# Compressed interaction network over embedding lookups with a top MLP

A Trainium2 kernel in raw Bass, and a series of changes to it. Each change is traced through the code, then its result is given.

The batch is taken in chunks of 32 samples: Pool gathers embedding rows, SP stores them to DRAM and reloads them as `rot`, `rest_rot` and the doubled `xrep`. DVE forms pairwise products in units of two tiles, and PE multiplies them by the layer weights into one PSUM bank per layer. Plain units are multiplied in F32 from the ring `z_plain`; split units go through `z_whole`, which ACT rounds into `z_high` and Pool or DVE subtracts into `z_low`, both F32R. ACT evacuates layers 0 and 1 into `h` and `kept01` and layer 2 into `kept2`, DVE sums the kept maps, and a three-layer top network, part of whose first layer is issued earlier, finishes at the end. Each engine has its own program, and only counting semaphores order them across the rings and the alternating chunk halves.

## The inputs

The reference program's inputs, by name, type and shape:

~~~text
dense_ctx: float32 [512, 16]
ids: int32 [512, 32]
tbl_0: float32 [1000, 16]
tbl_1: float32 [12500, 16]
tbl_2: float32 [1250, 16]
tbl_3: float32 [12500, 16]
tbl_4: float32 [12500, 16]
tbl_5: float32 [1000, 16]
tbl_6: float32 [1250, 16]
tbl_7: float32 [1000, 16]
tbl_8: float32 [125000, 16]
tbl_9: float32 [125000, 16]
tbl_10: float32 [12500, 16]
tbl_11: float32 [12500, 16]
tbl_12: float32 [125000, 16]
tbl_13: float32 [1250, 16]
tbl_14: float32 [1250, 16]
tbl_15: float32 [12500, 16]
tbl_16: float32 [125000, 16]
tbl_17: float32 [1250, 16]
tbl_18: float32 [12500, 16]
tbl_19: float32 [12500, 16]
tbl_20: float32 [1250, 16]
tbl_21: float32 [1250, 16]
tbl_22: float32 [1000, 16]
tbl_23: float32 [1000, 16]
tbl_24: float32 [1250, 16]
tbl_25: float32 [12500, 16]
tbl_26: float32 [1000, 16]
tbl_27: float32 [1250, 16]
tbl_28: float32 [125000, 16]
tbl_29: float32 [1000, 16]
tbl_30: float32 [1000, 16]
tbl_31: float32 [12500, 16]
W_top1: float32 [272, 512]
b_top1: float32 [512]
W_top2: float32 [512, 256]
b_top2: float32 [256]
W_top3: float32 [256, 1]
L0_rec_W0: float32 [128, 1024]
L0_rec_b0: float32 [128]
L0_rec_W1: float32 [128, 2048]
L0_rec_b1: float32 [128]
L0_rec_W2: float32 [128, 2048]
L0_rec_b2: float32 [128]
~~~

## The kernel

This version passes the check below.

~~~python
from contextlib import ExitStack
import concourse.bass as bass
from concourse import mybir
F32 = mybir.dt.float32
F32R = mybir.dt.float32r
I32 = mybir.dt.int32
ALU = mybir.AluOpType
ACT = mybir.ActivationFunctionType
AX_X = mybir.AxisListType.X
P = 128
FIELDS = 32
EMB = 16
HALF = 64
COLS = 512
SAMPLES = COLS // EMB
QUARTER = P // FIELDS
LOOKUPS = SAMPLES // QUARTER
PAIR_TILES = FIELDS // 2 // QUARTER
ROWS = FIELDS + FIELDS // 2
REST = 3 * FIELDS
CROSS_TILES = FIELDS * HALF // P
UNIT = 2
UNITS = CROSS_TILES // UNIT
UNITS0 = PAIR_TILES // UNIT
SPLIT = {1: "pool", 2: "pool", 4: "dve", 5: "pool", 6: "dve"}
SPLITS = len(SPLIT)
PLAINS = UNITS - SPLITS
PLAIN_RING = 4
SPLIT_RING = 4
LAG = 2
LOW_LAG = 1
XREP_PARTS = 4
ROT_DMAS = 3
TOP_DMAS = 5
EARLY_TOPS = 3
GATHER_TURNS = ([], [0, 1, 2, 3], [4, 5, 6, 7])
CHUNK_SPLITS = 2 * SPLITS
CHUNK_PLAINS = 2 * PLAINS + UNITS0
assert 2 * CHUNK_SPLITS % SPLIT_RING == 0 and 2 * CHUNK_PLAINS % PLAIN_RING == 0
def fixed(c, value):
    return isinstance(c, int) and c == value
def cin_tower(nc, ids, table, w0a, w0b, w0_rest, w1, w2, biases, dense,
              top1, top1_bias, top2, top2_bias, top3, out):
    chunks = ids.shape[1] // LOOKUPS - 1
    batch = chunks * SAMPLES
    hidden1 = top1.shape[1]
    hidden2 = top2.shape[2]
    tiles1 = hidden1 // P
    tiles2 = hidden2 // P
    assert chunks % 2 == 0 and chunks >= 6 and batch <= COLS
    assert tiles1 == EARLY_TOPS + 1 and tiles2 <= 2
    x0_dram = nc.dram_tensor("x0_rows", (chunks, ROWS, COLS), F32, kind="Internal").ap()
    with ExitStack() as ctx:
        def sb(name, shape, dt=F32):
            return ctx.enter_context(nc.sbuf_tensor(name, shape, dt))
        def bank(name):
            return ctx.enter_context(nc.psum_tensor(name, [P, COLS], F32))
        def sem(name):
            return ctx.enter_context(nc.semaphore(name))
        idx_local = sb("idx_local", [P, (chunks + 1) * LOOKUPS], I32)
        idx_offset = idx_local[:, chunks * LOOKUPS:(chunks + 1) * LOOKUPS]
        idx = sb("idx", [P, 2, LOOKUPS], I32)
        gathered = sb("gathered", [P, 2, LOOKUPS * EMB])
        rot = sb("rot", [P, PAIR_TILES + 1, COLS])
        rest_rot = sb("rest_rot", [FIELDS, 2, COLS])
        xrep = sb("xrep", [P, 2, CROSS_TILES, COLS])
        z_plain = sb("z_plain", [P, PLAIN_RING, UNIT, COLS])
        z_whole = sb("z_whole", [P, SPLIT_RING, UNIT, COLS])
        z_high = sb("z_high", [P, SPLIT_RING, UNIT, COLS], F32R)
        z_low = sb("z_low", [P, SPLIT_RING, UNIT, COLS], F32R)
        rest_whole = sb("rest_whole", [FIELDS, COLS])
        rest_parts = sb("rest_parts", [REST, COLS], F32R)
        kept01 = sb("kept01", [P, 2, COLS])
        kept2 = sb("kept2", [P, COLS])
        w0_sb = sb("w0_sb", [P, PAIR_TILES, P])
        w0b_sb = sb("w0b_sb", [P, PAIR_TILES, P])
        w_sb = [None, sb("w1_sb", [P, CROSS_TILES, P]), sb("w2_sb", [P, CROSS_TILES, P])]
        w_high = [None] + [sb(f"w{i}_high", [P, SPLITS, UNIT, P], F32R) for i in (1, 2)]
        w_low = [None] + [sb(f"w{i}_low", [P, SPLITS, UNIT, P], F32R) for i in (1, 2)]
        w_rest = sb("w_rest", [REST, P])
        w_rest_parts = sb("w_rest_parts", [REST, P], F32R)
        bias_sb = sb("bias_sb", [P, 3])
        sums01 = sb("sums01", [P, batch])
        sums2 = sb("sums2", [P, batch])
        top1_bias_sb = sb("top1_bias_sb", [P, tiles1])
        top2_bias_sb = sb("top2_bias_sb", [P, tiles2])
        top3_sb = sb("top3_sb", [P, tiles2])
        out_sb = sb("out_sb", [1, batch])
        dense_sb = sb("dense_sb", [EMB, batch])
        top1d_sb = sb("top1d_sb", [EMB, hidden1])
        spare = xrep[:, 0, :, :].rearrange("p j n -> p (j n)")
        top1_sb = spare[:, 0:2 * hidden1].rearrange("p (t n) -> p t n", t=2)
        top2_sb = spare[:, 2 * hidden1:2 * hidden1 + tiles1 * hidden2].rearrange("p (t n) -> p t n", t=tiles1)
        hid1 = z_plain[:].rearrange("p r u n -> p (r u) n")[:, 0:tiles1, 0:batch]
        hid2 = z_plain[:].rearrange("p r u n -> p (r u) n")[:, tiles1:tiles1 + tiles2, 0:batch]
        y = [bank("y0"), bank("y1"), bank("y2")]
        h = [bank("h0"), bank("h1")]
        mlp = [bank(f"mlp{i}") for i in range(EARLY_TOPS)] + [h[0]]
        ids_loaded = sem("ids_loaded")
        w0_loaded = sem("w0_loaded")
        w_loaded = [None, sem("w1_loaded"), sem("w2_loaded")]
        bias_loaded = sem("bias_loaded")
        dense_loaded = sem("dense_loaded")
        top_loaded = sem("top_loaded")
        idx_ready = sem("idx_ready")
        pool_steps = sem("pool_steps")
        rows_gathered = [sem("rows_gathered_a"), sem("rows_gathered_b")]
        x0_stored = [sem("x0_stored_a"), sem("x0_stored_b")]
        rot_loaded = sem("rot_loaded")
        xrep_loaded = [[sem(f"xrep_loaded_{'ab'[u]}{q}") for q in range(XREP_PARTS)] for u in range(2)]
        w0_folded = sem("w0_folded")
        w_high_ready = sem("w_high_ready")
        w_low_ready = sem("w_low_ready")
        plain_made = sem("plain_made")
        plain_used = sem("plain_used")
        whole_made = sem("whole_made")
        high_made = sem("high_made")
        low_made = {"dve": sem("low_made_dve"), "pool": sem("low_made_pool")}
        split_used = sem("split_used")
        rest_made = sem("rest_made")
        rest_high = sem("rest_high")
        rest_low = sem("rest_low")
        rest_used = sem("rest_used")
        h_ready = [sem("h0_ready"), sem("h1_ready")]
        kept_ready = [sem("kept0_ready"), sem("kept1_ready"), sem("kept2_ready")]
        kept01_summed = sem("kept01_summed")
        kept2_summed = sem("kept2_summed")
        hid1_acc = sem("hid1_acc")
        hid1_ready = sem("hid1_ready")
        hid2_acc = sem("hid2_acc")
        hid2_ready = sem("hid2_ready")
        score_acc = sem("score_acc")
        score_ready = sem("score_ready")
        out_stored = sem("out_stored")
        def plain0(c, k):
            return k if fixed(c, 0) else UNITS0 + CHUNK_PLAINS * (c - 1) + PLAINS + k
        def plain_number(layer, c, k):
            before = sum(1 for j in range(k) if j not in SPLIT)
            if layer == 2:
                before += PLAINS + (0 if fixed(c, chunks - 1) else UNITS0)
            return UNITS0 + CHUNK_PLAINS * c + before
        def split_number(layer, c, k):
            before = sum(1 for j in range(k) if j in SPLIT) + (SPLITS if layer == 2 else 0)
            return CHUNK_SPLITS * c + before
        def low_number(layer, c, k):
            same = [j for j in SPLIT if SPLIT[j] == SPLIT[k]]
            return 2 * len(same) * c + (len(same) if layer == 2 else 0) + sum(1 for j in same if j < k)
        def plain_slot(layer, u, c, k):
            at = k if layer == 0 and fixed(c, 0) else (
                plain0(u, k) if layer == 0 and u else
                plain0(2, k) if layer == 0 else plain_number(layer, c if fixed(c, chunks - 1) else u, k))
            return at % PLAIN_RING
        def split_slot(layer, u, k):
            return split_number(layer, u, k) % SPLIT_RING
        def over_chunks(eng, pair):
            pair(0, 1, True, False)
            with eng.Fori(1, chunks // 2 - 1) as i:
                pair(2 * i, i + 1, False, False)
            pair(chunks - 2, chunks // 2, False, True)
        block = ctx.enter_context(nc.Block())
        @block.sync
        def _(sp):
            sp.dma_start(idx_local[:], ids).then_inc(ids_loaded, 16)
            sp.dma_start(w0_sb[:], w0a).then_inc(w0_loaded, 16)
            sp.dma_start(w0b_sb[:], w0b).then_inc(w0_loaded, 16)
            for part in range(3):
                sp.dma_start(w_rest[FIELDS * part:FIELDS * (part + 1), :], w0_rest).then_inc(w0_loaded, 16)
            sp.dma_start(bias_sb[:], biases).then_inc(bias_loaded, 16)
            sp.dma_start(w_sb[1][:], w1).then_inc(w_loaded[1], 16)
            sp.dma_start(w_sb[2][:], w2).then_inc(w_loaded[2], 16)
            sp.dma_start(dense_sb[:], dense).then_inc(dense_loaded, 16)
            sp.dma_start(top1d_sb[:], top1[2 * P:2 * P + EMB, :]).then_inc(dense_loaded, 16)
            def store_x0(c, u, n):
                sp.wait_ge(rows_gathered[u], 16 * LOOKUPS * n)
                rows = x0_dram[c].rearrange("f (s n) -> (f s) n", s=QUARTER)
                sp.dma_start(rows[0:P, :], gathered[:, u, :]).then_inc(x0_stored[u], 16)
                sp.dma_start(rows[P:ROWS * QUARTER, :], gathered[0:P // 2, u, :]).then_inc(x0_stored[u], 16)
            def load_rot(c, u, n, start):
                sp.wait_ge(x0_stored[u], 32 * n)
                if not start:
                    sp.wait_ge(rest_made, c)
                    sp.wait_ge(plain_made, plain0(c - 1, UNITS0))
                at = x0_dram[c]
                def window(first_row, *dims):
                    return bass.AP(tensor=at.tensor, offset=at[first_row:first_row + 1, :].offset,
                                   ap=[[COLS * step, count] for step, count in dims] + [[1, COLS]])
                sp.dma_start(rot[:, 0, :], window(0, (1, FIELDS), (0, QUARTER))).then_inc(rot_loaded, 16)
                sp.dma_start(rot[:, 1:1 + PAIR_TILES, :],
                             window(0, (1, FIELDS), (1, QUARTER * PAIR_TILES))).then_inc(rot_loaded, 16)
                sp.dma_start(rest_rot[:], window(0, (1, FIELDS), (FIELDS // 2, 2))).then_inc(rot_loaded, 16)
            def load_xrep(c, u, n, first):
                if not first:
                    sp.wait_ge(plain_made, plain_number(2, c - 2, UNITS))
                    sp.wait_ge(whole_made, split_number(2, c - 2, UNITS))
                per = CROSS_TILES // XREP_PARTS
                for q in range(XREP_PARTS):
                    for half in range(2):
                        win = x0_dram[c][2 * per * q + half:2 * per * q + half + 1, :]
                        src = bass.AP(tensor=win.tensor, offset=win.offset,
                                      ap=[[0, HALF], [2 * COLS, per], [1, COLS]])
                        sp.dma_start(xrep[HALF * half:HALF * (half + 1), u, per * q:per * (q + 1), :],
                                     src).then_inc(xrep_loaded[u][q], 16)
            def pair(c, n, first, last):
                for u in range(2):
                    store_x0(c + u, u, n)
                    load_rot(c + u, u, n, first and u == 0)
                    load_xrep(c + u, u, n, first)
            over_chunks(sp, pair)
            sp.dma_start(top1_bias_sb[:], top1_bias).then_inc(top_loaded, 16)
            sp.dma_start(top2_bias_sb[:], top2_bias).then_inc(top_loaded, 16)
            sp.dma_start(top3_sb[:], top3).then_inc(top_loaded, 16)
            sp.wait_ge(plain_made, plain_number(2, chunks - 2, UNITS))
            sp.wait_ge(whole_made, split_number(2, chunks - 2, UNITS))
            sp.dma_start(top1_sb, top1[0:2 * P, :].rearrange("(t p) n -> p t n", t=2)).then_inc(top_loaded, 16)
            sp.dma_start(top2_sb, top2).then_inc(top_loaded, 16)
            sp.wait_ge(score_ready, 1)
            sp.dma_start(out, out_sb[:]).then_inc(out_stored, 16)
            sp.wait_ge(out_stored, 16)
        def make_rest_low(eng, ns, c):
            eng.wait_ge(rest_high, 3 * c + 1)
            ns.tensor_tensor(out=rest_parts[0:FIELDS, :], in0=rest_whole[:],
                             in1=rest_parts[0:FIELDS, :].bitcast(F32),
                             op=ALU.subtract).then_inc(rest_low, 1)
        def make_low(eng, ns, who, layer, c, u, k):
            slot = split_slot(layer, u, k)
            eng.wait_ge(high_made, split_number(layer, c, k) + 1)
            ns.tensor_tensor(out=z_low[:, slot, :, :], in0=z_whole[:, slot, :, :],
                             in1=z_high[:, slot, :, :].bitcast(F32),
                             op=ALU.subtract).then_inc(low_made[who], 1)
        @block.gpsimd
        def _(pool):
            def begin_gathers(c, u, n):
                if not fixed(n, 0):
                    pool.wait_ge(x0_stored[u], 32 * n)
                    pool.sem_inc(pool_steps, 1)
                pool.wait_ge(ids_loaded, 16)
                nc.gpsimd.tensor_tensor(out=idx[:, u, :],
                                        in0=idx_local[:, bass.ds(c * LOOKUPS, LOOKUPS)],
                                        in1=idx_offset, op=ALU.add).then_inc(idx_ready, 1)
                pool.wait_ge(idx_ready, c + 1)
                pool.sem_inc(pool_steps, 1)
            def gather(u, q):
                nc.gpsimd.indirect_dma_start(
                    out=gathered[:, u, q * EMB:(q + 1) * EMB], out_offset=None, in_=table,
                    in_offset=bass.IndirectOffsetOnAxis(ap=idx[:, u, q:q + 1], axis=0),
                ).then_inc(rows_gathered[u], 16)
            def pair(c0, n, first, last):
                for u in range(2):
                    c = c0 + u
                    if not last:
                        begin_gathers(c + 2, u, n)
                    ahead, between, behind = ([], [], []) if last else GATHER_TURNS
                    for layer in (1, 2):
                        for at, k in enumerate([k for k in sorted(SPLIT) if SPLIT[k] == "pool"]):
                            make_low(pool, nc.gpsimd, "pool", layer, c, u, k)
                            if layer == 1 and at == 0:
                                for q in ahead:
                                    gather(u, q)
                        if layer == 1:
                            for q in between:
                                gather(u, q)
                            if not (last and u == 1):
                                make_rest_low(pool, nc.gpsimd, c + 1)
                            for q in behind:
                                gather(u, q)
            for u in range(2):
                begin_gathers(u, u, 0)
                for q in range(LOOKUPS):
                    gather(u, q)
            make_rest_low(pool, nc.gpsimd, 0)
            over_chunks(pool, pair)
        @block.vector
        def _(dve):
            dve.wait_ge(w0_loaded, 16 * 5)
            nc.vector.tensor_tensor(out=w0_sb[:], in0=w0_sb[:], in1=w0b_sb[:], op=ALU.add).then_inc(w0_folded, 1)
            dve.wait_ge(w_high_ready, 1)
            nc.vector.tensor_tensor(out=w_rest_parts[2 * FIELDS:REST, :], in0=w_rest[2 * FIELDS:REST, :],
                                    in1=w_rest_parts[2 * FIELDS:REST, :].bitcast(F32),
                                    op=ALU.subtract).then_inc(w_low_ready, 1)
            for layer in (1, 2):
                for j, k in enumerate(sorted(SPLIT)):
                    dve.wait_ge(w_high_ready, 1 + (layer - 1) * SPLITS + j + 1)
                    nc.vector.tensor_tensor(out=w_low[layer][:, j, :, :],
                                            in0=w_sb[layer][:, UNIT * k:UNIT * (k + 1), :],
                                            in1=w_high[layer][:, j, :, :].bitcast(F32),
                                            op=ALU.subtract).then_inc(w_low_ready, 1)
            def make_layer0(c, u):
                dve.wait_ge(rot_loaded, 16 * ROT_DMAS * (c + 1))
                if not fixed(c, 0):
                    dve.wait_ge(rest_low, c)
                    dve.wait_ge(rest_high, 3 * c)
                nc.vector.tensor_tensor(out=rest_whole[:], in0=rest_rot[:, 1, :],
                                        in1=rest_rot[:, 0, :], op=ALU.mult).then_inc(rest_made, 1)
                for k in range(UNITS0):
                    if not fixed(c, 0):
                        dve.wait_ge(plain_used, plain0(c, k) - PLAIN_RING + 1)
                    nc.vector.tensor_tensor(
                        out=z_plain[:, plain_slot(0, u, c, k), :, :],
                        in0=rot[:, 1 + UNIT * k:1 + UNIT * (k + 1), :],
                        in1=rot[:, 0:1, :].to_broadcast([P, UNIT, COLS]),
                        op=ALU.mult).then_inc(plain_made, 1)
            def make_unit(layer, c, u, k, start):
                if k in SPLIT:
                    number = split_number(layer, c, k)
                    out, made = z_whole[:, split_slot(layer, u, k), :, :], whole_made
                    if not (start and number < SPLIT_RING):
                        l2, c2, k2 = earlier_split(layer, c, k)
                        dve.wait_ge(low_made[SPLIT[k2]], low_number(l2, c2, k2) + 1)
                else:
                    number = plain_number(layer, c, k)
                    out, made = z_plain[:, plain_slot(layer, u, c, k), :, :], plain_made
                    if not (start and number < PLAIN_RING):
                        dve.wait_ge(plain_used, number - PLAIN_RING + 1)
                nc.vector.tensor_tensor(
                    out=out, in0=xrep[:, u, UNIT * k:UNIT * (k + 1), :],
                    in1=h[layer - 1][:].unsqueeze(1).to_broadcast([P, UNIT, COLS]),
                    op=ALU.mult).then_inc(made, 1)
            def earlier_split(layer, c, k):
                order = [(layer_, k_) for layer_ in (1, 2) for k_ in sorted(SPLIT)]
                at = order.index((layer, k)) - SPLIT_RING
                back = 0
                while at < 0:
                    at += len(order)
                    back += 1
                return order[at][0], c - back, order[at][1]
            def sum_kept(c, u):
                cols = bass.ds(c * SAMPLES, SAMPLES)
                dve.wait_ge(kept_ready[0], c + 1)
                dve.wait_ge(kept_ready[1], c + 1)
                nc.vector.tensor_reduce(out=sums01[:, cols],
                                        in_=kept01[:, u, :].rearrange("p (s e) -> p s e", e=EMB),
                                        axis=AX_X, op=ALU.add).then_inc(kept01_summed, 1)
                dve.wait_ge(kept_ready[2], c + 1)
                nc.vector.tensor_reduce(out=sums2[:, cols], in_=kept2[:].rearrange("p (s e) -> p s e", e=EMB),
                                        axis=AX_X, op=ALU.add).then_inc(kept2_summed, 1)
            def make_layer(layer, c, u, n, start):
                dve.wait_ge(h_ready[layer - 1], 2 * (c + 1))
                due = []
                for k in range(UNITS):
                    if layer == 1 and k % (UNITS // XREP_PARTS) == 0:
                        q = k // (UNITS // XREP_PARTS)
                        dve.wait_ge(xrep_loaded[u][q], 32 * n)
                    make_unit(layer, c, u, k, start)
                    for j in [j for j in due if k - j >= LAG or k == UNITS - 1]:
                        make_low(dve, nc.vector, "dve", layer, c, u, j)
                        due.remove(j)
                    if SPLIT.get(k) == "dve":
                        due.append(k)
                assert not due
            def pair(c0, n, first, last):
                for u in range(2):
                    c = c0 + u
                    start = first and u == 0
                    end = last and u == 1
                    make_layer(1, c, u, n, start)
                    if not end:
                        make_layer0(c + 1, 1 - u)
                    if not start:
                        sum_kept(c - 1, 1 - u)
                    make_layer(2, c, u, n, False)
            make_layer0(0, 0)
            over_chunks(dve, pair)
            sum_kept(chunks - 1, 1)
            dve.wait_ge(score_acc, 1)
            nc.vector.tensor_copy(out_sb[:], y[2][0:1, 0:batch]).then_inc(score_ready, 1)
        @block.tensor
        def _(pe):
            def layer0(c, u):
                if not fixed(c, 0):
                    pe.wait_ge(h_ready[0], 2 * c)
                    pe.wait_ge(kept_ready[0], c)
                for k in range(UNITS0):
                    pe.wait_ge(plain_made, plain0(c, k) + 1)
                    for t in range(UNIT):
                        last = nc.tensor.matmul(y[0][:], w0_sb[:, UNIT * k + t, :],
                                                z_plain[:, plain_slot(0, u, c, k), t, :],
                                                start=k + t == 0, stop=False)
                    last.then_inc(plain_used, 1)
                pe.wait_ge(rest_low, c + 1)
                pe.wait_ge(rest_high, 3 * (c + 1))
                nc.tensor.matmul(y[0][:], w_rest_parts[:], rest_parts[:],
                                 start=False, stop=True).then_inc(rest_used, 1)
            def low_product(layer, c, u, k):
                pe.wait_ge(low_made[SPLIT[k]], low_number(layer, c, k) + 1)
                slot = split_slot(layer, u, k)
                for t in range(UNIT):
                    last = nc.tensor.matmul(y[layer][:], w_high[layer][:, sorted(SPLIT).index(k), t, :],
                                            z_low[:, slot, t, :], start=False, stop=False)
                last.then_inc(split_used, 1)
            def cross(layer, c, u, start):
                if not start:
                    if layer == 1:
                        pe.wait_ge(h_ready[1], 2 * c)
                    pe.wait_ge(kept_ready[layer], c)
                due = []
                for k in range(UNITS):
                    if k in SPLIT:
                        pe.wait_ge(high_made, split_number(layer, c, k) + 1)
                        slot = split_slot(layer, u, k)
                        j = sorted(SPLIT).index(k)
                        for t in range(UNIT):
                            nc.tensor.matmul(y[layer][:], w_high[layer][:, j, t, :], z_high[:, slot, t, :],
                                             start=False, stop=False)
                            nc.tensor.matmul(y[layer][:], w_low[layer][:, j, t, :], z_high[:, slot, t, :],
                                             start=False, stop=False)
                    else:
                        pe.wait_ge(plain_made, plain_number(layer, c, k) + 1)
                        if k == UNITS - 1:
                            for j in due:
                                low_product(layer, c, u, j)
                            due = []
                        for t in range(UNIT):
                            last = nc.tensor.matmul(y[layer][:], w_sb[layer][:, UNIT * k + t, :],
                                                    z_plain[:, plain_slot(layer, u, c, k), t, :],
                                                    start=k + t == 0, stop=k == UNITS - 1 and t == UNIT - 1)
                        last.then_inc(plain_used, 1)
                    for j in [j for j in due if k - j >= LOW_LAG]:
                        low_product(layer, c, u, j)
                        due.remove(j)
                    if k in SPLIT:
                        due.append(k)
            def pair(c0, n, first, last):
                for u in range(2):
                    c = c0 + u
                    start = first and u == 0
                    cross(1, c, u, start)
                    if not (last and u == 1):
                        layer0(c + 1, 1 - u)
                    if last and u == 1:
                        top_first(slice(0, batch - SAMPLES), chunks - 1)
                    cross(2, c, u, start)
            def top_dense(t):
                nc.tensor.matmul(mlp[t][:, 0:batch], top1d_sb[:, P * t:P * (t + 1)], dense_sb[:],
                                 start=True, stop=False)
            def top_first(cols, summed):
                pe.wait_ge(top_loaded, 16 * TOP_DMAS)
                pe.wait_ge(kept01_summed, summed)
                for t in range(tiles1):
                    if t >= EARLY_TOPS and summed < chunks:
                        top_dense(t)
                    nc.tensor.matmul(mlp[t][:, cols], top1_sb[:, 0, P * t:P * (t + 1)], sums01[:, cols],
                                     start=False, stop=False)
            pe.wait_ge(dense_loaded, 32)
            for t in range(EARLY_TOPS):
                top_dense(t)
            pe.wait_ge(w0_folded, 1)
            pe.wait_ge(w_low_ready, 1)
            layer0(0, 0)
            pe.wait_ge(w_low_ready, 1 + 2 * SPLITS)
            over_chunks(pe, pair)
            top_first(slice(batch - SAMPLES, batch), chunks)
            pe.wait_ge(kept2_summed, chunks)
            for t in range(tiles1):
                nc.tensor.matmul(mlp[t][:, 0:batch], top1_sb[:, 1, P * t:P * (t + 1)], sums2[:],
                                 start=False, stop=True).then_inc(hid1_acc, 1)
            for t in range(tiles2):
                for k in range(tiles1):
                    pe.wait_ge(hid1_ready, k + 1)
                    last = nc.tensor.matmul(y[t][:, 0:batch], top2_sb[:, k, P * t:P * (t + 1)], hid1[:, k, :],
                                            start=k == 0, stop=k == tiles1 - 1)
                last.then_inc(hid2_acc, 1)
            for k in range(tiles2):
                pe.wait_ge(hid2_ready, k + 1)
                last = nc.tensor.matmul(y[2][0:1, 0:batch], top3_sb[:, k:k + 1], hid2[:, k, :],
                                        start=k == 0, stop=k == tiles2 - 1)
            last.then_inc(score_acc, 1)
        @block.scalar
        def _(act):
            def relu(dst, src, bias):
                return nc.scalar.activation(dst, src, ACT.Relu, bias=bias)
            def round_high(dst, src):
                return nc.scalar.activation(dst, src, ACT.Copy)
            def make_high(layer, c, u, k, start):
                act.wait_ge(whole_made, split_number(layer, c, k) + 1)
                if not (start and split_number(layer, c, k) < SPLIT_RING):
                    act.wait_ge(split_used, split_number(layer, c, k) - SPLIT_RING + 1)
                slot = split_slot(layer, u, k)
                round_high(z_high[:, slot, :, :], z_whole[:, slot, :, :]).then_inc(high_made, 1)
            def make_rest_high(c, parts):
                if 0 in parts:
                    act.wait_ge(rest_made, c + 1)
                    if not fixed(c, 0):
                        act.wait_ge(rest_used, c)
                for part in parts:
                    round_high(rest_parts[FIELDS * part:FIELDS * (part + 1), :],
                               rest_whole[:]).then_inc(rest_high, 1)
            def evacuate(layer, c, u, rest_of=None):
                if layer == 0:
                    act.wait_ge(rest_used, c + 1)
                else:
                    act.wait_ge(plain_used, plain_number(1, c, UNITS))
                up = slice(HALF, P)
                bias = bias_sb[up, layer:layer + 1]
                relu(h[layer][up, :], y[layer][up, :], bias).then_inc(h_ready[layer], 1)
                relu(h[layer][0:HALF, :], y[layer][up, :], bias).then_inc(h_ready[layer], 1)
                if rest_of is not None:
                    make_rest_high(rest_of, (1, 2))
                if layer == 0 and not (fixed(c, 0) or fixed(c, 1)):
                    act.wait_ge(kept01_summed, c - 1)
                relu(kept01[HALF * layer:HALF * (layer + 1), u, :], y[layer][0:HALF, :],
                     bias_sb[0:HALF, layer:layer + 1]).then_inc(kept_ready[layer], 1)
            def evacuate2(c):
                act.wait_ge(plain_used, plain_number(2, c, UNITS))
                if not fixed(c, 0):
                    act.wait_ge(kept2_summed, c)
                relu(kept2[:], y[2][:], bias_sb[:, 2:3]).then_inc(kept_ready[2], 1)
            def pair(c0, n, first, last):
                for u in range(2):
                    c = c0 + u
                    start = first and u == 0
                    end = last and u == 1
                    for j, k in enumerate(sorted(SPLIT)):
                        make_high(1, c, u, k, start)
                        if j == 1 and not start:
                            evacuate2(c - 1)
                    if not end:
                        make_rest_high(c + 1, (0,))
                    evacuate(1, c, u, None if end else c + 1)
                    for j, k in enumerate(sorted(SPLIT)):
                        make_high(2, c, u, k, False)
                        if j == 1 and not end:
                            evacuate(0, c + 1, 1 - u)
            act.wait_ge(w0_loaded, 16 * 5)
            round_high(w_rest_parts[:], w_rest[:]).then_inc(w_high_ready, 1)
            for layer in (1, 2):
                act.wait_ge(w_loaded[layer], 16)
                for j, k in enumerate(sorted(SPLIT)):
                    round_high(w_high[layer][:, j, :, :],
                               w_sb[layer][:, UNIT * k:UNIT * (k + 1), :]).then_inc(w_high_ready, 1)
            act.wait_ge(bias_loaded, 16)
            make_rest_high(0, (0, 1, 2))
            evacuate(0, 0, 0)
            over_chunks(act, pair)
            evacuate2(chunks - 1)
            act.wait_ge(top_loaded, 16 * TOP_DMAS)
            for t in range(tiles1):
                act.wait_ge(hid1_acc, t + 1)
                relu(hid1[:, t, :], mlp[t][:, 0:batch], top1_bias_sb[:, t:t + 1]).then_inc(hid1_ready, 1)
            for t in range(tiles2):
                act.wait_ge(hid2_acc, t + 1)
                relu(hid2[:, t, :], y[t][:, 0:batch], top2_bias_sb[:, t:t + 1]).then_inc(hid2_ready, 1)
_INS = ["ids", "table", "w0a", "w0b", "w0_rest", "w1", "w2", "biases", "dense",
        "top1", "top1_bias", "top2", "top2_bias", "top3"]
def _laid_out(inputs):
    import numpy as np
    f = {k: np.asarray(v) for k, v in inputs.items()}
    a = {}
    tables = [f[f"tbl_{i}"] for i in range(FIELDS)]
    starts = np.cumsum([0] + [t.shape[0] for t in tables[:-1]])
    batch = f["ids"].shape[0]
    chunks = batch // SAMPLES
    rows = f["ids"].T.reshape(FIELDS, chunks, QUARTER, LOOKUPS).transpose(0, 2, 1, 3).reshape(P, -1)
    offsets = np.repeat(starts.astype(rows.dtype), QUARTER * LOOKUPS).reshape(P, LOOKUPS)
    a["ids"] = np.concatenate([rows, offsets], axis=1)
    a["table"] = np.concatenate(tables, axis=0)
    w0 = f["L0_rec_W0"].reshape(P, FIELDS, FIELDS)
    g, k, t = np.meshgrid(np.arange(FIELDS), np.arange(QUARTER), np.arange(PAIR_TILES), indexing="ij")
    other = (g + PAIR_TILES * k + t) % FIELDS
    a["w0a"] = w0[:, g, other].reshape(P, P, PAIR_TILES).transpose(1, 2, 0)
    w0b = w0[:, other, g]
    w0b[:, :, 0, 0] = 0
    a["w0b"] = w0b.reshape(P, P, PAIR_TILES).transpose(1, 2, 0)
    g = np.arange(FIELDS)
    a["w0_rest"] = w0[:, g, (g + FIELDS // 2) % FIELDS].T
    for i in (1, 2):
        w = f[f"L0_rec_W{i}"].reshape(P, CROSS_TILES, P)
        a[f"w{i}"] = w.transpose(2, 1, 0)
    a["biases"] = np.stack([f[f"L0_rec_b{i}"] for i in range(3)], axis=1)
    a["dense"] = f["dense_ctx"].T
    a["top1"] = f["W_top1"]
    a["top1_bias"] = f["b_top1"].reshape(-1, P).T
    a["top2"] = f["W_top2"].reshape(-1, P, f["W_top2"].shape[1]).transpose(1, 0, 2)
    a["top2_bias"] = f["b_top2"].reshape(-1, P).T
    a["top3"] = f["W_top3"].reshape(-1, P).T
    return {k: np.ascontiguousarray(v) for k, v in a.items()}
def kernel(**inputs):
    import numpy as np
    import concourse.bacc as bacc
    from concourse.bass_utils import run_bass_kernel_spmd
    laid = _laid_out(inputs)
    batch = np.asarray(inputs["ids"]).shape[0]
    nc = bacc.Bacc("TRN2", target_bir_lowering=False, num_devices=1)
    args = [nc.dram_tensor(name, laid[name].shape, mybir.dt.from_np(laid[name].dtype),
                           kind="ExternalInput").ap() for name in _INS]
    out = nc.dram_tensor("score", (1, batch), F32, kind="ExternalOutput").ap()
    cin_tower(nc, *args, out)
    r = run_bass_kernel_spmd(nc, [{name: laid[name] for name in _INS}], core_ids=[0])
    return r.results[0]["score"].reshape(batch, 1)
~~~

## The check

Each version is built for the chip and then run in the instruction-level simulator with its race detector on. The run must end, and the outputs must be finite and agree with the reference within bounds. A version can fail by a data race (a PSUM bank conflict among them), a semaphore race, a deadlock, NaN or inf, wrong values, a read of memory that it has not written, or a refusal by the build. The simulator fills memory that was never written with NaN and refuses most reads of bytes that still belong to an earlier tile.

## Change 1, to the kernel above

~~~diff
--- before.py
+++ after.py
@@ -22,7 +22,7 @@
 UNIT = 2
 UNITS = CROSS_TILES // UNIT
 UNITS0 = PAIR_TILES // UNIT
-SPLIT = {1: "pool", 2: "pool", 4: "dve", 5: "pool", 6: "dve"}
+SPLIT = {1: "pool", 2: "dve", 3: "pool", 5: "pool", 6: "dve"}
 SPLITS = len(SPLIT)
 PLAINS = UNITS - SPLITS
 PLAIN_RING = 4
@@ -31,9 +31,8 @@
 LOW_LAG = 1
 XREP_PARTS = 4
 ROT_DMAS = 3
-TOP_DMAS = 5
-EARLY_TOPS = 3
-GATHER_TURNS = ([], [0, 1, 2, 3], [4, 5, 6, 7])
+TOP_DMAS = 7
+GATHER_TURNS = ([0,1,2,3], [4,5],[6,7])
 CHUNK_SPLITS = 2 * SPLITS
 CHUNK_PLAINS = 2 * PLAINS + UNITS0
 assert 2 * CHUNK_SPLITS % SPLIT_RING == 0 and 2 * CHUNK_PLAINS % PLAIN_RING == 0
@@ -48,7 +47,7 @@
     tiles1 = hidden1 // P
     tiles2 = hidden2 // P
     assert chunks % 2 == 0 and chunks >= 6 and batch <= COLS
-    assert tiles1 == EARLY_TOPS + 1 and tiles2 <= 2
+    assert tiles1 <= 4 and tiles2 <= 2
     x0_dram = nc.dram_tensor("x0_rows", (chunks, ROWS, COLS), F32, kind="Internal").ap()
     with ExitStack() as ctx:
         def sb(name, shape, dt=F32):
@@ -86,21 +85,22 @@
         top2_bias_sb = sb("top2_bias_sb", [P, tiles2])
         top3_sb = sb("top3_sb", [P, tiles2])
         out_sb = sb("out_sb", [1, batch])
-        dense_sb = sb("dense_sb", [EMB, batch])
-        top1d_sb = sb("top1d_sb", [EMB, hidden1])
-        spare = xrep[:, 0, :, :].rearrange("p j n -> p (j n)")
+        spare = z_whole[:].rearrange("p r u n -> p (r u n)")
         top1_sb = spare[:, 0:2 * hidden1].rearrange("p (t n) -> p t n", t=2)
-        top2_sb = spare[:, 2 * hidden1:2 * hidden1 + tiles1 * hidden2].rearrange("p (t n) -> p t n", t=tiles1)
+        top1d_sb = spare[0:EMB, 2 * hidden1:3 * hidden1]
+        top2_sb = spare[:, 3 * hidden1:3 * hidden1 + tiles1 * hidden2].rearrange("p (t n) -> p t n", t=tiles1)
+        dense_at = 3 * hidden1 + tiles1 * hidden2
+        dense_sb = spare[0:EMB, dense_at:dense_at + batch]
+        assert dense_at + batch <= SPLIT_RING * UNIT * COLS
         hid1 = z_plain[:].rearrange("p r u n -> p (r u) n")[:, 0:tiles1, 0:batch]
         hid2 = z_plain[:].rearrange("p r u n -> p (r u) n")[:, tiles1:tiles1 + tiles2, 0:batch]
         y = [bank("y0"), bank("y1"), bank("y2")]
         h = [bank("h0"), bank("h1")]
-        mlp = [bank(f"mlp{i}") for i in range(EARLY_TOPS)] + [h[0]]
+        mlp = [bank(f"mlp{i}") for i in range(3)] + [h[0]]
         ids_loaded = sem("ids_loaded")
         w0_loaded = sem("w0_loaded")
         w_loaded = [None, sem("w1_loaded"), sem("w2_loaded")]
         bias_loaded = sem("bias_loaded")
-        dense_loaded = sem("dense_loaded")
         top_loaded = sem("top_loaded")
         idx_ready = sem("idx_ready")
         pool_steps = sem("pool_steps")
@@ -168,8 +168,6 @@
             sp.dma_start(bias_sb[:], biases).then_inc(bias_loaded, 16)
             sp.dma_start(w_sb[1][:], w1).then_inc(w_loaded[1], 16)
             sp.dma_start(w_sb[2][:], w2).then_inc(w_loaded[2], 16)
-            sp.dma_start(dense_sb[:], dense).then_inc(dense_loaded, 16)
-            sp.dma_start(top1d_sb[:], top1[2 * P:2 * P + EMB, :]).then_inc(dense_loaded, 16)
             def store_x0(c, u, n):
                 sp.wait_ge(rows_gathered[u], 16 * LOOKUPS * n)
                 rows = x0_dram[c].rearrange("f (s n) -> (f s) n", s=QUARTER)
@@ -209,9 +207,11 @@
             sp.dma_start(top1_bias_sb[:], top1_bias).then_inc(top_loaded, 16)
             sp.dma_start(top2_bias_sb[:], top2_bias).then_inc(top_loaded, 16)
             sp.dma_start(top3_sb[:], top3).then_inc(top_loaded, 16)
-            sp.wait_ge(plain_made, plain_number(2, chunks - 2, UNITS))
-            sp.wait_ge(whole_made, split_number(2, chunks - 2, UNITS))
+            for who, s in low_made.items():
+                sp.wait_ge(s, 2 * sum(1 for e in SPLIT.values() if e == who) * chunks)
+            sp.dma_start(dense_sb, dense).then_inc(top_loaded, 16)
             sp.dma_start(top1_sb, top1[0:2 * P, :].rearrange("(t p) n -> p t n", t=2)).then_inc(top_loaded, 16)
+            sp.dma_start(top1d_sb, top1[2 * P:2 * P + EMB, :]).then_inc(top_loaded, 16)
             sp.dma_start(top2_sb, top2).then_inc(top_loaded, 16)
             sp.wait_ge(score_ready, 1)
             sp.dma_start(out, out_sb[:]).then_inc(out_stored, 16)
@@ -426,32 +426,20 @@
                     cross(1, c, u, start)
                     if not (last and u == 1):
                         layer0(c + 1, 1 - u)
-                    if last and u == 1:
-                        top_first(slice(0, batch - SAMPLES), chunks - 1)
                     cross(2, c, u, start)
-            def top_dense(t):
-                nc.tensor.matmul(mlp[t][:, 0:batch], top1d_sb[:, P * t:P * (t + 1)], dense_sb[:],
-                                 start=True, stop=False)
-            def top_first(cols, summed):
-                pe.wait_ge(top_loaded, 16 * TOP_DMAS)
-                pe.wait_ge(kept01_summed, summed)
-                for t in range(tiles1):
-                    if t >= EARLY_TOPS and summed < chunks:
-                        top_dense(t)
-                    nc.tensor.matmul(mlp[t][:, cols], top1_sb[:, 0, P * t:P * (t + 1)], sums01[:, cols],
-                                     start=False, stop=False)
-            pe.wait_ge(dense_loaded, 32)
-            for t in range(EARLY_TOPS):
-                top_dense(t)
             pe.wait_ge(w0_folded, 1)
             pe.wait_ge(w_low_ready, 1)
             layer0(0, 0)
             pe.wait_ge(w_low_ready, 1 + 2 * SPLITS)
             over_chunks(pe, pair)
-            top_first(slice(batch - SAMPLES, batch), chunks)
+            pe.wait_ge(top_loaded, 16 * TOP_DMAS)
+            pe.wait_ge(kept01_summed, chunks)
             pe.wait_ge(kept2_summed, chunks)
             for t in range(tiles1):
-                nc.tensor.matmul(mlp[t][:, 0:batch], top1_sb[:, 1, P * t:P * (t + 1)], sums2[:],
+                cols = slice(P * t, P * (t + 1))
+                nc.tensor.matmul(mlp[t][:, 0:batch], top1d_sb[:, cols], dense_sb, start=True, stop=False)
+                nc.tensor.matmul(mlp[t][:, 0:batch], top1_sb[:, 0, cols], sums01[:], start=False, stop=False)
+                nc.tensor.matmul(mlp[t][:, 0:batch], top1_sb[:, 1, cols], sums2[:],
                                  start=False, stop=True).then_inc(hid1_acc, 1)
             for t in range(tiles2):
                 for k in range(tiles1):
~~~

The change reassigns the split units, issues the gathers earlier, and loads the first two top layers' weights and the dense inputs into z_whole at the end, running every top matmul after the chunk loop. Two things are to be checked: whether SP's low_made waits cover every read of z_whole before the loads overwrite it, and whether the new SPLIT leaves no wait cycle among make_unit, make_high, make_low and low_product.

`z_whole` is read by ACT's `round_high(z_high[:, slot, :, :], z_whole[:, slot, :, :])` and by the subtract in `make_low`, which waits `high_made` at `split_number(layer, c, k) + 1`. A finished low part therefore stands after ACT's read, and through `whole_made` after DVE's write. Pool makes units 1, 3, 5 and DVE units 2, 6, in two layers: 6 * chunks and 4 * chunks, the two counts SP waits for. No read of the ring remains before the four loads; with the three earlier DMAs `top_loaded` reaches 16 * 7.

Number a layer's splits b to b+4. DVE's units 1, 2, 3, 5 wait for low parts b-4 to b-1 of the previous layer, unit 6 for b, Pool's unit 1. ACT's highs wait `split_used` b-3 to b+1; the last needs `low_product` of unit 1, which PE issues after unit 2's high products. DVE's lows 2 and 6 follow units 4 and 7. Pool's `make_rest_low` needs `make_layer0(c + 1, 1 - u)`, which DVE runs before layer 2. Every wait names earlier work, so no circle closes.

Verdict: it passes the check.

Result: the version passed the check.

## Change 2, on top of change 1

~~~diff
--- before.py
+++ after.py
@@ -177,7 +177,6 @@
                 sp.wait_ge(x0_stored[u], 32 * n)
                 if not start:
                     sp.wait_ge(rest_made, c)
-                    sp.wait_ge(plain_made, plain0(c - 1, UNITS0))
                 at = x0_dram[c]
                 def window(first_row, *dims):
                     return bass.AP(tensor=at.tensor, offset=at[first_row:first_row + 1, :].offset,
~~~

The change removes from load_rot the wait on plain_made, leaving the waits on x0_stored and rest_made before the DMAs into rot and rest_rot. Two things are to be checked: whether the multiply that reads rest_rot for chunk c-1 has finished before rest_rot is reloaded, and whether SP's remaining waits place the DMAs into rot after every layer-0 product of chunk c-1.

`make_layer0` issues the multiply `in0=rest_rot[:, 1, :]`, `in1=rest_rot[:, 0, :]` first, with `.then_inc(rest_made, 1)`, and then two products on `rot`. Chunk c-1's multiply is increment c of `rest_made`, and `load_rot` waits for c. The reload of `rest_rot` therefore follows its only reader.

Take chunk 1, where `start` is false because u is 1. `x0_stored[1]` at 32 counts two stores of `gathered[:, 1, :]`, which rest on gathers and involve no DVE work. `rest_made` at 1 is chunk 0's multiply. Behind that multiply DVE still has the product for k = 0, reading `rot[:, 1:3, :]`, and for k = 1, reading `rot[:, 3:5, :]`; both also read `rot[:, 0:1, :]`. They signal only `plain_made`, and SP has waited on no value of it by then.

The first DMA writes `rot[:, 0, :]` from `x0_dram[1]`, with nothing placing it after chunk 0's second product. The DMA into `rot[:, 1:1 + PAIR_TILES, :]` is equally unordered. This is a data race on `rot`, and on a chip chunk 0's products could mix two chunks.

Verdict: it fails with a data race.

Result: the version failed with a data race.

~~~text
RaceCondition: Single-core race (core 0)
WRITE(rot) without proper synchronization with prior op READ(rot) which is DVE instruction #15, but this WRITE is only synchronized with DVE instructions through #13. The current op is SDMA packets on HWDGE queue of SP (qSPDynamicHW) engines 0,1,2,3,4,5,6,7,8,9,10,11,12,13,14,15 (#24 on engine 0).
Prior Instruction I-645 : DVE TensorTensor out=[dt.float32@z_plain_set+1024:[[4096, 128], [1, 1024]]] in=[dt.float32@rot_set+1536:[[2560, 128], [1, 1024]], dt.float32@rot_set:[[2560, 128], [0, 2], [1, 512]]] op=AluOpType.mult  update:S[plain_made]++1
[cut]
~~~

## Change 3, on top of change 1

~~~diff
--- before.py
+++ after.py
@@ -32,7 +32,7 @@
 XREP_PARTS = 4
 ROT_DMAS = 3
 TOP_DMAS = 7
-GATHER_TURNS = ([0,1,2,3], [4,5],[6,7])
+GATHER_TURNS = ([0, 1], [2, 3, 4], [5, 6, 7])
 CHUNK_SPLITS = 2 * SPLITS
 CHUNK_PLAINS = 2 * PLAINS + UNITS0
 assert 2 * CHUNK_SPLITS % SPLIT_RING == 0 and 2 * CHUNK_PLAINS % PLAIN_RING == 0
~~~

The change redistributes the eight gathers of a chunk over the three places in the Pool loop, moving some of them later. Two things are to be checked: whether each gather is still issued once per chunk, so that rows_gathered reaches the count store_x0 waits for, and whether make_rest_low, now ahead of three gathers, can complete without needing the rows those gathers bring.

The three lists hold 0, 1, then 2, 3, 4, then 5, 6, 7. Pool issues `ahead` after its first low part of layer 1, `between` after its third, and `behind` after `make_rest_low`, all under `layer == 1`. Each index is issued once, adding 8 * 16 = 128 to `rows_gathered[u]`. `store_x0` waits `16 * LOOKUPS * n`, which is 128n. `begin_gathers` waits `x0_stored[u]` at 32n before the next set, so no later set can fill that count early.

`make_rest_low(pool, nc.gpsimd, c + 1)` waits `rest_high` 3(c+1)+1, raised by ACT once `rest_made` is c+2 and `rest_used` is c+1. DVE's multiply for chunk c+1 waits `rot_loaded` 48(c+2). Those DMAs read `x0_dram[c+1]`, whose gathers Pool issued one chunk earlier or in the prologue. SP issues `load_rot` for c+1 before it waits for the rows of c+2. Gathers 5, 6 and 7 bring rows of c+2, so nothing in this chain needs them, and Pool passes on to issue them.

Verdict: it passes the check.

Result: the version passed the check.
